# Rework of the semaphore handshakes: message-slot recycling in the gather pipeline, and start credits for the projection and segment-sum loops

A Trainium2 kernel in raw Bass, reviewed for correctness before it was run.

## The reference

~~~python
import numpy as np
import jax
import jax.numpy as jnp
def _softmax(x, axis=-1):
    return jax.nn.softmax(x, axis=axis)
def _gelu(x):
    return jax.nn.gelu(x, approximate=True)
def _silu(x):
    return jax.nn.silu(x)
def _sigmoid(x):
    return jax.nn.sigmoid(x)
def _layernorm(x, axis=-1, eps=1e-05):
    m = jnp.mean(x, axis=axis, keepdims=True)
    v = jnp.var(x, axis=axis, keepdims=True)
    return (x - m) / jnp.sqrt(v + eps)
def _scatter_add(tgt, idx, src, axis=0):
    return tgt.at[idx].add(src)
def _segment_sum(src, seg, n):
    return jax.ops.segment_sum(src, seg, n)
kernel_name = 'mk_gnn_preln_d1_gnn_r8_4a04e2'
def setup_inputs(seed: int=0):
    np.random.seed(seed)
    _w = jnp.asarray
    def _rec_inputs():
        import jax
        import jax.numpy as jnp
        _gk = jax.random.key(seed)
        x = -0.0003713 + 1 * jax.random.normal(jax.random.fold_in(_gk, 1), (12500, 128), jnp.float32)
        src = jax.random.randint(jax.random.fold_in(_gk, 2), (200000,), 0, 12500, jnp.int32)
        dst = jnp.minimum((12500 * jax.random.uniform(jax.random.fold_in(_gk, 3), (200000,)) ** 2.0).astype(jnp.int32), 99999)
        _o = jnp.argsort(dst, stable=True)
        src = src[_o]
        dst = dst[_o]
        edge_type_4 = jax.random.randint(jax.random.fold_in(_gk, 12), (200000,), 0, 4, jnp.int32)
        return (x, src, dst, edge_type_4)
    x, src, dst, edge_type_4 = _rec_inputs()
    def _L0_gnn_setup():
        import jax, jax.numpy as jnp
        import numpy as np
        N_NODES = 12500
        N_EDGES = 75000
        IN_FEATS = 128
        OUT_FEATS = 128
        N_ETYPES = 4
        key = jax.random.key(seed)
        k_x, k_ei, k_et, k_w, k_b = jax.random.split(key, 5)
        x = jax.random.normal(k_x, (N_NODES, IN_FEATS), dtype=jnp.float32)
        edge_index = jax.random.randint(k_ei, (2, N_EDGES), 0, N_NODES, dtype=jnp.int64)
        edge_types = jax.random.randint(k_et, (N_EDGES,), 0, N_ETYPES, dtype=jnp.int64)
        W = jax.random.normal(k_w, (N_ETYPES, IN_FEATS, OUT_FEATS), dtype=jnp.float32) * (1.0 / np.sqrt(IN_FEATS))
        b = jax.random.normal(k_b, (N_ETYPES, OUT_FEATS), dtype=jnp.float32) * 0.01
        return {'x': x, 'edge_index': edge_index, 'edge_types': edge_types, 'W': W, 'b': b}
    _L0_gnn_all = _L0_gnn_setup()
    _L0_gnn_in = {k: v for k, v in _L0_gnn_all.items() if k in ('W', 'b')}
    del _L0_gnn_all
    return {'x': x, 'src': src, 'dst': dst, 'edge_type_4': edge_type_4, 'L0_gnn_W': _L0_gnn_in['W'], 'L0_gnn_b': _L0_gnn_in['b']}
def reference(x, src, dst, edge_type_4, L0_gnn_W, L0_gnn_b):
    import jax
    import jax.numpy as jnp
    def _L0_gnn_ref(x, edge_index, edge_types, W, b):
        import jax, jax.numpy as jnp
        import numpy as np
        N_NODES = 12500
        N_EDGES = 75000
        IN_FEATS = 128
        OUT_FEATS = 128
        N_ETYPES = 4
        N = x.shape[0]
        src, dst = (edge_index[0], edge_index[1])
        xs = x[src]
        msgs = jnp.zeros((xs.shape[0], W.shape[2]), dtype=x.dtype)
        for i in range(W.shape[0]):
            mask = (edge_types == i)[:, None]
            msgs = msgs + jnp.where(mask, xs @ W[i] + b[i], 0.0)
        out = jax.ops.segment_sum(msgs, dst, num_segments=N)
        return out
    edge_index = jnp.stack([src, dst])
    h = jnp.maximum(_layernorm(x, axis=-1), 0.0)
    x = x + _L0_gnn_ref(h, edge_index, edge_type_4, L0_gnn_W, L0_gnn_b)
    return x
_drawn_inputs = setup_inputs
def setup_inputs(seed=0):
    import zlib
    import numpy as np
    out = dict(_drawn_inputs(seed))
    spreads = {}
    factors = {'L0_gnn_b': 2.754}
    for name, (base, spread) in spreads.items():
        noise = np.random.default_rng([zlib.crc32(name.encode()), seed]).standard_normal(out[name].shape)
        drawn = base * np.exp(spread * noise) if base else spread * noise
        out[name] = jnp.asarray(drawn.astype(out[name].dtype))
    for name, factor in factors.items():
        out[name] = (out[name] * factor).astype(out[name].dtype)
    return out
~~~

## The kernel before

This version passed the check below.

~~~python
import concourse.bass as bass
import numpy as np
from concourse import mybir
F32 = mybir.dt.float32
I32 = mybir.dt.int32
ALU = mybir.AluOpType
ACT = mybir.ActivationFunctionType
AX = mybir.AxisListType
P = 128
EPS = 1e-5
SB_TILES = 8
SLOTS = 3
GROUP = 14
def gnn_program(nc, x, src, dst, etype, w, b, out, table):
    n_nodes, d = x.shape
    n_edges = src.shape[0]
    n_types = w.shape[0]
    assert d == P
    node_tiles = -(-n_nodes // P)
    full_node_tiles = n_nodes // P
    node_tail = n_nodes - full_node_tiles * P
    edge_tiles = -(-n_edges // P)
    full_edge_tiles = n_edges // P
    edge_tail = n_edges - full_edge_tiles * P
    chunks = -(-edge_tiles // P)
    full_chunks = full_edge_tiles // P
    tail_rows = full_edge_tiles - full_chunks * P
    sb_per_chunk = P // SB_TILES
    full_sbs = edge_tiles // SB_TILES
    last_tiles = edge_tiles - full_sbs * SB_TILES
    assert full_sbs % SLOTS == 0 and last_tiles and edge_tail and node_tail
    assert node_tiles % GROUP == 0 and GROUP % 2 == 0
    groups = node_tiles // GROUP
    ydim = n_types * d
    pad_dst = node_tiles * P - 1
    assert pad_dst >= n_nodes
    def sb(name, shape, dt=F32):
        return nc.alloc_sbuf_tensor(name, shape, dt)
    def ps(name, shape):
        return nc.alloc_psum_tensor(name, shape, F32)
    def sem(name):
        return nc.alloc_semaphore(name)
    acc = sb("acc", [P, node_tiles, d])
    table_row = sb("table_row", [P, chunks, P], I32)
    dst_col = sb("dst_col", [P, chunks, P])
    ident = sb("ident", [P, P])
    node_iota = sb("node_iota", [P, P])
    tile_base = sb("tile_base", [P, node_tiles])
    src_rows = sb("src_rows", [P, chunks, P], I32)
    type_rows = sb("type_rows", [P, chunks, P], I32)
    dst_rows = sb("dst_rows", [P, chunks, P], I32)
    row_f = sb("row_f", [P, chunks, P])
    dst_f = sb("dst_f", [P, chunks, P])
    lohi = sb("lohi", [P, 2, chunks])
    lohi_sb = sb("lohi_sb", [chunks, 2, sb_per_chunk], I32)
    ranges_by_chunk = sb("ranges_by_chunk", [chunks, sb_per_chunk, 4], I32)
    ranges = sb("ranges", [1, chunks, sb_per_chunk * 4], I32)
    w_sb = sb("w_sb", [d, n_types, d])
    bias = sb("bias", [P, ydim])
    stats = sb("stats", [P, GROUP, 6])
    mean_var = sb("mean_var", [P, groups, GROUP, 2])
    std = sb("std", [P, groups, GROUP])
    rstd = sb("rstd", [P, groups, GROUP])
    shift = sb("shift", [P, groups, GROUP])
    eps = sb("eps", [P, 1])
    h = sb("h", [P, 2, d])
    h_t = sb("h_t", [P, 2, P])
    y = sb("y", [P, 2, 2, ydim])
    row_stage = sb("row_stage", [P, SLOTS, SB_TILES], I32)
    messages = sb("messages", [P, SLOTS, SB_TILES, d])
    onehot = sb("onehot", [P, SB_TILES, P])
    ps_t = ps("ps_t", [P, 2, 512])
    ps_y = ps("ps_y", [P, 2, 512])
    ps_sum = ps("ps_sum", [P, 2, 512])
    loaded_dst = sem("loaded_dst")
    loaded_src = sem("loaded_src")
    loaded_w = sem("loaded_w")
    loaded_x = [sem(f"loaded_x{g}") for g in range(groups)]
    consts = sem("consts")
    chain = sem("chain")
    pads_set = sem("pads_set")
    acc_pad_set = sem("acc_pad_set")
    rows_f_ready = sem("rows_f_ready")
    transposed = sem("transposed")
    untransposed = sem("untransposed")
    ranges_made = sem("ranges_made")
    ranges_ready = sem("ranges_ready")
    stats_ready = sem("stats_ready")
    std_ready = sem("std_ready")
    norm_ready = sem("norm_ready")
    h_ready = sem("h_ready")
    h_transposed = sem("h_transposed")
    h_t_ready = sem("h_t_ready")
    y_done = sem("y_done")
    y_ready = sem("y_ready")
    y_stored = [sem(f"y_stored{k}") for k in range(2)]
    stage_ready = sem("stage_ready")
    slot_free = [sem(f"slot_free{k}") for k in range(SLOTS)]
    gathered = [sem(f"gathered{k}") for k in range(SLOTS)]
    onehot_ready = sem("onehot_ready")
    half_free = sem("half_free")
    pair_added = sem("pair_added")
    slots_taken = sem("slots_taken")
    stored = sem("stored")
    flat_ranges = ranges[:, :, :].rearrange("p c s -> p (c s)")
    flat_rows = table_row[:, :, :].rearrange("p c t -> p (c t)")
    flat_dst = dst_col[:, :, :].rearrange("p c t -> p (c t)")
    flat_acc = acc[:, :, :].rearrange("p n f -> p (n f)")
    chunk_edges = P * P
    n_transposes = 2 * chunks + 2
    def halves(tiles):
        return (0, -(-tiles // 2)), (-(-tiles // 2), tiles)
    def load_range(eng, s):
        regs = [eng.alloc_register(f"{eng.engine.name}_{n}_{nc.next_id()}") for n in ("lo", "hi")]
        eng.reg_load(regs, flat_ranges[0:1, bass.ds(s * 4, 2)])
        return (eng.snap(regs[0], min_val=0, max_val=node_tiles - 1),
                eng.snap(regs[1], min_val=1, max_val=node_tiles), regs)
    with nc.Block() as block:
        @block.sync
        def _(sp):
            for n, (rows, dram, signal) in enumerate(((dst_rows, dst, loaded_dst), (src_rows, src, loaded_src),
                                                      (type_rows, etype, loaded_src))):
                sp.dma_start(rows[:, 0:full_chunks, :],
                             dram[0:full_chunks * chunk_edges].rearrange("(c r e) -> r c e", r=P, e=P)).then_inc(signal, 16)
                at = full_chunks * chunk_edges
                sp.wait_ge(pads_set, n + 1)
                sp.dma_start(rows[0:tail_rows, full_chunks, :],
                             dram[at:at + tail_rows * P].rearrange("(r e) -> r e", e=P)).then_inc(signal, 16)
                at += tail_rows * P
                sp.dma_start(rows[tail_rows:tail_rows + 1, full_chunks, 0:edge_tail],
                             dram[at:at + edge_tail].rearrange("(r e) -> r e", r=1)).then_inc(signal, 16)
            sp.wait_ge(ranges_made, 1)
            sp.dma_start(ranges[:, :, :], ranges_by_chunk[:, :, :].rearrange("c s k -> c (s k)")).then_inc(ranges_ready, 16)
            with sp.Fori(0, node_tiles // 4) as i:
                for k in range(2):
                    sp.wait_ge(y_ready, i * 4 + (2 * (k + 1) + 2))
                    at = i * 4 + 2 * k
                    sp.dma_start(table[bass.ds(at * P, 2 * P), :].rearrange("(n p) f -> p n f", p=P),
                                 y[:, k, :, :]).then_inc(y_stored[k], 16)
            for k in range(node_tiles % 4 // 2):
                at = node_tiles - 2
                sp.wait_ge(y_ready, node_tiles + 2)
                sp.dma_start(table[at * P:node_tiles * P, :].rearrange("(n p) f -> p n f", p=P),
                             y[:, k, :, :]).then_inc(y_stored[k], 16)
            sp.wait_ge(stored, 1)
            half = full_node_tiles // 2
            for a, z in ((0, half), (half, full_node_tiles)):
                sp.dma_start(out[a * P:z * P, :].rearrange("(n p) f -> p n f", p=P), acc[:, a:z, :]).then_inc(stored, 16)
            sp.dma_start(out[full_node_tiles * P:n_nodes, :], acc[0:node_tail, full_node_tiles, :]).then_inc(stored, 16)
            sp.wait_ge(stored, 1 + 3 * 16)
        @block.gpsimd
        def _(pool):
            pool.iota(node_iota[:, :], pattern=[[1, P]], base=0, channel_multiplier=0,
                      allow_small_or_imprecise_dtypes=True).then_inc(consts, 1)
            pool.iota(tile_base[:, :], pattern=[[P, node_tiles]], base=0, channel_multiplier=0,
                      allow_small_or_imprecise_dtypes=True).then_inc(consts, 1)
            pool.memset(ident[:, :], 0.0).then_inc(consts, 1)
            pool.wait_ge(consts, 3)
            pool.affine_select(out=ident[:, :], in_=ident[:, :], compare_op=ALU.not_equal, fill=1.0,
                               base=0, pattern=[[-1, P]], channel_multiplier=1).then_inc(consts, 1)
            pool.wait_ge(y_stored[0], 16 * (node_tiles // 4 + node_tiles % 4 // 2))
            pool.wait_ge(y_stored[1], 16 * (node_tiles // 4))
            def gather(k, tiles):
                for t in range(tiles):
                    pool.indirect_dma_start(
                        messages[:, k, t, :], None, table.rearrange("n (t f) -> (n t) f", f=d),
                        bass.IndirectOffsetOnAxis(ap=row_stage[:, k, t:t + 1], axis=0)).then_inc(gathered[k], 16)
            with pool.Fori(0, full_sbs // SLOTS) as i:
                for k in range(SLOTS):
                    pool.wait_ge(stage_ready, i * SLOTS + (k + 1))
                    pool.wait_ge(slot_free[k], i + 1)
                    pool.sem_inc(slots_taken, 1)
                    gather(k, SB_TILES)
            pool.wait_ge(stage_ready, full_sbs + 1)
            pool.wait_ge(slot_free[0], full_sbs // SLOTS + 1)
            gather(0, last_tiles)
        @block.scalar
        def _(act):
            act.dma_start(w_sb[:, :, :], w.rearrange("t i o -> i t o")).then_inc(loaded_w, 16)
            act.dma_start(bias[:, :], b.rearrange("(a t) o -> a (t o)", a=1).broadcast_to([P, ydim])).then_inc(loaded_w, 16)
            for g in range(groups):
                n = GROUP if g < groups - 1 else GROUP - 1
                act.dma_start(acc[:, g * GROUP:g * GROUP + n, :],
                              x[g * GROUP * P:(g * GROUP + n) * P, :].rearrange("(n p) f -> p n f", p=P)
                              ).then_inc(loaded_x[g], 16)
            act.wait_ge(acc_pad_set, 1)
            act.dma_start(acc[0:node_tail, full_node_tiles, :], x[full_node_tiles * P:n_nodes, :]).then_inc(loaded_x[-1], 16)
            with act.Fori(0, groups) as g:
                act.wait_ge(stats_ready, g + 1)
                nc.scalar.activation(std[:, bass.ds(g, 1), :], mean_var[:, bass.ds(g, 1), :, 1], ACT.Sqrt,
                                     bias=eps[:, 0:1]).then_inc(std_ready, 1)
                act.wait_ge(norm_ready, g + 1)
                with act.Fori(0, GROUP // 2) as i:
                    for k in range(2):
                        n = g * GROUP + i * 2 + k
                        act.wait_ge(h_transposed, n)
                        nc.scalar.activation(h[:, k, :], flat_acc[:, bass.ds(n * d, d)], ACT.Relu,
                                             bias=shift[:, bass.ds(g, 1), bass.ds(i * 2 + k, 1)],
                                             scale=rstd[:, bass.ds(g, 1), bass.ds(i * 2 + k, 1)]).then_inc(h_ready, 1)
                        act.wait_ge(h_transposed, n + 1)
                        act.wait_ge(y_done, n)
                        nc.scalar.copy(h_t[:, k, :], ps_t[:, k, 0:P]).then_inc(h_t_ready, 1)
            with act.Fori(0, full_sbs // SLOTS) as i:
                for k in range(SLOTS):
                    act.wait_ge(gathered[k], i * (16 * SB_TILES))
                    nc.scalar.copy(row_stage[:, k, :],
                                   flat_rows[:, bass.ds((i * SLOTS + k) * SB_TILES, SB_TILES)]).then_inc(stage_ready, 1)
            act.wait_ge(gathered[0], full_sbs // SLOTS * 16 * SB_TILES)
            nc.scalar.copy(row_stage[:, 0, 0:last_tiles],
                           flat_rows[:, full_sbs * SB_TILES:edge_tiles]).then_inc(stage_ready, 1)
        @block.vector
        def _(dve):
            links = [0]
            def link(ins):
                links[0] += 1
                ins.then_inc(chain, 1)
                dve.wait_ge(chain, links[0])
            nc.vector.memset(dst_rows[:, full_chunks, :], pad_dst).then_inc(pads_set, 1)
            nc.vector.memset(src_rows[:, full_chunks, :], 0).then_inc(pads_set, 1)
            nc.vector.memset(type_rows[:, full_chunks, :], 0).then_inc(pads_set, 1)
            nc.vector.memset(acc[:, full_node_tiles, :], 0.0).then_inc(acc_pad_set, 1)
            nc.vector.memset(ranges_by_chunk[:, :, :], 0)
            link(nc.vector.memset(eps[:, :], EPS))
            dve.wait_ge(loaded_dst, 3 * 16)
            nc.vector.tensor_copy(dst_f[:, :, :], dst_rows[:, :, :]).then_inc(rows_f_ready, 1)
            nc.vector.tensor_reduce(lohi[:, 0, :], dst_rows[:, :, :], AX.X, ALU.min).then_inc(rows_f_ready, 1)
            nc.vector.tensor_reduce(lohi[:, 1, :], dst_rows[:, :, :], AX.X, ALU.max).then_inc(rows_f_ready, 1)
            dve.wait_ge(loaded_src, 6 * 16)
            nc.vector.scalar_tensor_tensor(out=row_f[:, :, :], in0=src_rows[:, :, :], scalar=float(n_types),
                                           in1=type_rows[:, :, :], op0=ALU.mult, op1=ALU.add).then_inc(rows_f_ready, 1)
            for m, (op, out_) in enumerate(((ALU.min, lohi_sb[:, 0, :]), (ALU.max, lohi_sb[:, 1, :]))):
                dve.wait_ge(transposed, m + 1)
                ins = nc.vector.tensor_reduce(out_, ps_t[0:chunks, m, 0:P].rearrange("c (s t) -> c s t", t=SB_TILES),
                                              AX.X, op)
                ins.then_inc(untransposed, 1)
            dve.wait_ge(untransposed, 2)
            link(nc.vector.tensor_scalar(lohi_sb[:, :, :], lohi_sb[:, :, :], P.bit_length() - 1, None,
                                         ALU.arith_shift_right))
            nc.vector.tensor_copy(ranges_by_chunk[:, :, 0], lohi_sb[:, 0, :])
            nc.vector.tensor_scalar_add(ranges_by_chunk[:, :, 1], lohi_sb[:, 1, :], 1.0).then_inc(ranges_made, 1)
            for c in range(chunks):
                dve.wait_ge(transposed, 3 + 2 * c)
                nc.vector.tensor_copy(table_row[:, c, :], ps_t[:, 0, 0:P]).then_inc(untransposed, 1)
                dve.wait_ge(transposed, 4 + 2 * c)
                nc.vector.tensor_copy(dst_col[:, c, :], ps_t[:, 1, 0:P]).then_inc(untransposed, 1)
            dve.sem_inc(y_ready, 2)
            dve.wait_ge(loaded_w, 32)
            for g in range(groups):
                dve.wait_ge(loaded_x[g], 16 if g < groups - 1 else 32)
                for n in range(GROUP):
                    nc.vector.bn_stats(stats[:, n, :], acc[:, g * GROUP + n, :]).then_inc(chain, 1)
                links[0] += GROUP
                dve.wait_ge(chain, links[0])
                for n in range(GROUP):
                    ins = nc.vector.bn_aggr(mean_var[:, g, n, :], stats[:, n, :])
                    ins.then_inc(chain, 1)
                links[0] += GROUP
                dve.wait_ge(chain, links[0])
                dve.sem_inc(stats_ready, 1)
                dve.wait_ge(std_ready, g + 1)
                link(nc.vector.reciprocal(rstd[:, g, :], std[:, g, :]))
                nc.vector.scalar_tensor_tensor(out=shift[:, g, :], in0=mean_var[:, g, :, 0], scalar=-1.0,
                                               in1=rstd[:, g, :], op0=ALU.mult, op1=ALU.mult).then_inc(norm_ready, 1)
                for n in range(g * GROUP, (g + 1) * GROUP):
                    k = n // 2 % 2
                    dve.wait_ge(y_done, n + 2)
                    if n % 2 == 0 and n >= 4:
                        dve.wait_ge(y_stored[k], 16 * (n // 4))
                    nc.vector.tensor_tensor(y[:, k, n % 2, :], ps_y[:, n % 2, 0:ydim], bias[:, :],
                                            ALU.add).then_inc(y_ready, 1)
            q_reg = dve.alloc_register("dve_pair")
            before_reg = dve.alloc_register("dve_tile_before")
            dve.reg_mov(q_reg, 0)
            dve.reg_mov(before_reg, 0)
            dve.wait_ge(consts, 4)
            dve.wait_ge(ranges_ready, 16)
            link(nc.vector.memset(ps_sum[:, 1, 0:d], 0.0))
            def add_sums(parity, tile):
                dst_ap = flat_acc[:, bass.ds(tile * d, d)]
                return nc.vector.tensor_tensor(dst_ap, dst_ap, ps_sum[:, bass.ds(parity, 1), 0:d], ALU.add)
            def superblock(s, tiles):
                lo, hi, regs = load_range(dve, s)
                with dve.Fori(lo, hi) as j:
                    q = dve.snap(q_reg, min_val=0, max_val=1 << 20)
                    before = dve.snap(before_reg, min_val=0, max_val=node_tiles - 1)
                    for half, (a, z) in enumerate(halves(tiles)):
                        dve.wait_ge(half_free, q * 2 + (half + 1))
                        nc.vector.scalar_tensor_tensor(
                            out=onehot[:, a:z, :],
                            in0=node_iota[:, :].unsqueeze(1).broadcast_to([P, z - a, P]),
                            scalar=tile_base[:, bass.ds(j, 1)],
                            in1=flat_dst[:, bass.ds(s * SB_TILES + a, z - a)].unsqueeze(2).broadcast_to([P, z - a, P]),
                            op0=ALU.add, op1=ALU.is_equal).then_inc(onehot_ready, 1)
                    dve.wait_ge(pair_added, q)
                    dve.wait_ge(half_free, q * 2 + 2)
                    add_sums((q + 1) % 2, before).then_inc(pair_added, 1)
                    dve.reg_mov(before_reg, j)
                    dve.reg_add(q_reg, q_reg, 1)
                for r in regs:
                    dve.free_register(r)
            with dve.Fori(0, full_sbs) as s:
                superblock(s, SB_TILES)
            superblock(full_sbs, last_tiles)
            q = dve.snap(q_reg, min_val=0, max_val=1 << 20)
            dve.wait_ge(pair_added, q)
            dve.wait_ge(half_free, q * 2 + 2)
            add_sums((q + 1) % 2, dve.snap(before_reg, min_val=0, max_val=node_tiles - 1)).then_inc(stored, 1)
        @block.tensor
        def _(pe):
            pe.wait_ge(consts, 4)
            pe.wait_ge(rows_f_ready, 3)
            for m in range(2):
                nc.tensor.transpose(ps_t[0:chunks, m, 0:P], lohi[:, m, :], ident[:, :]).then_inc(transposed, 1)
            pe.wait_ge(rows_f_ready, 4)
            for c in range(chunks):
                for m, rows in enumerate((row_f, dst_f)):
                    pe.wait_ge(untransposed, 2 * c + m + 1)
                    nc.tensor.transpose(ps_t[:, m, 0:P], rows[:, c, :], ident[:, :]).then_inc(transposed, 1)
            pe.wait_ge(untransposed, n_transposes)
            pe.wait_ge(loaded_w, 32)
            def project(n, k):
                pe.wait_ge(h_t_ready, n + 1)
                pe.wait_ge(y_ready, n + 1)
                nc.tensor.matmul(ps_y[:, k, 0:ydim], h_t[:, k, :], w_sb[:, :, :].rearrange("i t o -> i (t o)"),
                                 start=True, stop=True).then_inc(y_done, 1)
            def transpose_h(n, k):
                pe.wait_ge(h_ready, n + 1)
                nc.tensor.transpose(ps_t[:, k, 0:P], h[:, k, :], ident[:, :]).then_inc(h_transposed, 1)
            pe.sem_inc(y_done, 1)
            with pe.Fori(0, node_tiles // 2) as i:
                for k in range(2):
                    n = i * 2 + k
                    transpose_h(n, k)
                    project(n, k)
            q_reg = pe.alloc_register("pe_pair")
            pe.reg_mov(q_reg, 0)
            pe.wait_ge(ranges_ready, 16)
            for k in range(SLOTS):
                pe.sem_inc(slot_free[k], 1)
            pe.sem_inc(half_free, 2)
            def superblock(s, k, tiles, needed):
                lo, hi, regs = load_range(pe, s)
                with pe.Fori(lo, hi):
                    q = pe.snap(q_reg, min_val=0, max_val=1 << 20)
                    parity = q % 2
                    pe.wait_ge(gathered[k], needed)
                    pe.wait_ge(pair_added, q)
                    for half, (a, z) in enumerate(halves(tiles)):
                        pe.wait_ge(onehot_ready, q * 2 + (half + 1))
                        for t in range(a, z):
                            ins = nc.tensor.matmul(ps_sum[:, bass.ds(parity, 1), 0:d], onehot[:, t, :],
                                                   messages[:, k, t, :], start=(t == 0), stop=(t == tiles - 1))
                        ins.then_inc(half_free, 1)
                    pe.reg_add(q_reg, q_reg, 1)
                pe.wait_ge(half_free, pe.snap(q_reg, min_val=0, max_val=1 << 20) * 2 + 2)
                pe.sem_inc(slot_free[k], 1)
                for r in regs:
                    pe.free_register(r)
            with pe.Fori(0, full_sbs // SLOTS) as i:
                for k in range(SLOTS):
                    superblock(i * SLOTS + k, k, SB_TILES, i * (16 * SB_TILES) + 16 * SB_TILES)
            superblock(full_sbs, 0, last_tiles, full_sbs // SLOTS * 16 * SB_TILES + 16 * last_tiles)
_INS = ["x", "src", "dst", "edge_type_4", "L0_gnn_W", "L0_gnn_b"]
def kernel(**inputs):
    import concourse.bacc as _bacc
    from concourse.bass_utils import run_bass_kernel_spmd as _run
    nc = _bacc.Bacc("TRN2", target_bir_lowering=False, num_devices=1)
    arrays, args = {}, []
    for name in _INS:
        a = np.ascontiguousarray(inputs[name])
        arrays[f"in_{name}"] = a
        args.append(nc.dram_tensor(f"in_{name}", a.shape, mybir.dt.from_np(a.dtype), kind="ExternalInput").ap())
    n_nodes, d = inputs["x"].shape
    n_types = inputs["L0_gnn_W"].shape[0]
    args.append(nc.dram_tensor("out", (n_nodes, d), F32, kind="ExternalOutput").ap())
    rows = -(-n_nodes // P) * P
    args.append(nc.dram_tensor("message_table", (rows, n_types * d), F32).ap())
    gnn_program(nc, *args)
    r = _run(nc, [arrays], core_ids=[0])
    return r.results[0]["out"]
~~~

## The change

The change makes the slot handshake a single chain: ScalarE waits for a message slot to be released before staging its row indices, and GpSimd then needs only the staging signal before gathering. It also gives `h_transposed`, `y_done` and `pair_added` starting credits, so every first-trip wait needs a real increment instead of passing at zero. The memset of bank 1 of the PSUM sum buffer `ps_sum` now signals `pair_added`, so the usual per-trip waits on both engines order it.

~~~diff
--- before.py
+++ after.py
@@ -167,13 +167,11 @@
                         bass.IndirectOffsetOnAxis(ap=row_stage[:, k, t:t + 1], axis=0)).then_inc(gathered[k], 16)
             with pool.Fori(0, full_sbs // SLOTS) as i:
                 for k in range(SLOTS):
                     pool.wait_ge(stage_ready, i * SLOTS + (k + 1))
-                    pool.wait_ge(slot_free[k], i + 1)
                     pool.sem_inc(slots_taken, 1)
                     gather(k, SB_TILES)
             pool.wait_ge(stage_ready, full_sbs + 1)
-            pool.wait_ge(slot_free[0], full_sbs // SLOTS + 1)
             gather(0, last_tiles)
         @block.scalar
         def _(act):
             act.dma_start(w_sb[:, :, :], w.rearrange("t i o -> i t o")).then_inc(loaded_w, 16)
@@ -192,21 +190,21 @@
                 act.wait_ge(norm_ready, g + 1)
                 with act.Fori(0, GROUP // 2) as i:
                     for k in range(2):
                         n = g * GROUP + i * 2 + k
-                        act.wait_ge(h_transposed, n)
+                        act.wait_ge(h_transposed, n + 1)
                         nc.scalar.activation(h[:, k, :], flat_acc[:, bass.ds(n * d, d)], ACT.Relu,
                                              bias=shift[:, bass.ds(g, 1), bass.ds(i * 2 + k, 1)],
                                              scale=rstd[:, bass.ds(g, 1), bass.ds(i * 2 + k, 1)]).then_inc(h_ready, 1)
-                        act.wait_ge(h_transposed, n + 1)
-                        act.wait_ge(y_done, n)
+                        act.wait_ge(h_transposed, n + 2)
+                        act.wait_ge(y_done, n + 1)
                         nc.scalar.copy(h_t[:, k, :], ps_t[:, k, 0:P]).then_inc(h_t_ready, 1)
             with act.Fori(0, full_sbs // SLOTS) as i:
                 for k in range(SLOTS):
-                    act.wait_ge(gathered[k], i * (16 * SB_TILES))
+                    act.wait_ge(slot_free[k], i + 1)
                     nc.scalar.copy(row_stage[:, k, :],
                                    flat_rows[:, bass.ds((i * SLOTS + k) * SB_TILES, SB_TILES)]).then_inc(stage_ready, 1)
-            act.wait_ge(gathered[0], full_sbs // SLOTS * 16 * SB_TILES)
+            act.wait_ge(slot_free[0], full_sbs // SLOTS + 1)
             nc.scalar.copy(row_stage[:, 0, 0:last_tiles],
                            flat_rows[:, full_sbs * SB_TILES:edge_tiles]).then_inc(stage_ready, 1)
         @block.vector
         def _(dve):
@@ -262,9 +260,9 @@
                 nc.vector.scalar_tensor_tensor(out=shift[:, g, :], in0=mean_var[:, g, :, 0], scalar=-1.0,
                                                in1=rstd[:, g, :], op0=ALU.mult, op1=ALU.mult).then_inc(norm_ready, 1)
                 for n in range(g * GROUP, (g + 1) * GROUP):
                     k = n // 2 % 2
-                    dve.wait_ge(y_done, n + 2)
+                    dve.wait_ge(y_done, n + 3)
                     if n % 2 == 0 and n >= 4:
                         dve.wait_ge(y_stored[k], 16 * (n // 4))
                     nc.vector.tensor_tensor(y[:, k, n % 2, :], ps_y[:, n % 2, 0:ydim], bias[:, :],
                                             ALU.add).then_inc(y_ready, 1)
@@ -273,9 +271,9 @@
             dve.reg_mov(q_reg, 0)
             dve.reg_mov(before_reg, 0)
             dve.wait_ge(consts, 4)
             dve.wait_ge(ranges_ready, 16)
-            link(nc.vector.memset(ps_sum[:, 1, 0:d], 0.0))
+            nc.vector.memset(ps_sum[:, 1, 0:d], 0.0).then_inc(pair_added, 1)
             def add_sums(parity, tile):
                 dst_ap = flat_acc[:, bass.ds(tile * d, d)]
                 return nc.vector.tensor_tensor(dst_ap, dst_ap, ps_sum[:, bass.ds(parity, 1), 0:d], ALU.add)
             def superblock(s, tiles):
@@ -290,9 +288,9 @@
                             in0=node_iota[:, :].unsqueeze(1).broadcast_to([P, z - a, P]),
                             scalar=tile_base[:, bass.ds(j, 1)],
                             in1=flat_dst[:, bass.ds(s * SB_TILES + a, z - a)].unsqueeze(2).broadcast_to([P, z - a, P]),
                             op0=ALU.add, op1=ALU.is_equal).then_inc(onehot_ready, 1)
-                    dve.wait_ge(pair_added, q)
+                    dve.wait_ge(pair_added, q + 1)
                     dve.wait_ge(half_free, q * 2 + 2)
                     add_sums((q + 1) % 2, before).then_inc(pair_added, 1)
                     dve.reg_mov(before_reg, j)
                     dve.reg_add(q_reg, q_reg, 1)
@@ -301,9 +299,9 @@
             with dve.Fori(0, full_sbs) as s:
                 superblock(s, SB_TILES)
             superblock(full_sbs, last_tiles)
             q = dve.snap(q_reg, min_val=0, max_val=1 << 20)
-            dve.wait_ge(pair_added, q)
+            dve.wait_ge(pair_added, q + 1)
             dve.wait_ge(half_free, q * 2 + 2)
             add_sums((q + 1) % 2, dve.snap(before_reg, min_val=0, max_val=node_tiles - 1)).then_inc(stored, 1)
         @block.tensor
         def _(pe):
@@ -325,9 +323,10 @@
                                  start=True, stop=True).then_inc(y_done, 1)
             def transpose_h(n, k):
                 pe.wait_ge(h_ready, n + 1)
                 nc.tensor.transpose(ps_t[:, k, 0:P], h[:, k, :], ident[:, :]).then_inc(h_transposed, 1)
-            pe.sem_inc(y_done, 1)
+            pe.sem_inc(h_transposed, 1)
+            pe.sem_inc(y_done, 2)
             with pe.Fori(0, node_tiles // 2) as i:
                 for k in range(2):
                     n = i * 2 + k
                     transpose_h(n, k)
@@ -343,9 +342,9 @@
                 with pe.Fori(lo, hi):
                     q = pe.snap(q_reg, min_val=0, max_val=1 << 20)
                     parity = q % 2
                     pe.wait_ge(gathered[k], needed)
-                    pe.wait_ge(pair_added, q)
+                    pe.wait_ge(pair_added, q + 1)
                     for half, (a, z) in enumerate(halves(tiles)):
                         pe.wait_ge(onehot_ready, q * 2 + (half + 1))
                         for t in range(a, z):
                             ins = nc.tensor.matmul(ps_sum[:, bass.ds(parity, 1), 0:d], onehot[:, t, :],
~~~

## The check

The check is the build for the chip, then a run in the instruction-level simulator with its race detector on. The run must end, and the outputs must be finite and agree with the reference within bounds. The ways it can end:

A. it passes
B. a data race: two accesses to the same memory (SBUF, PSUM or DRAM) that nothing orders, a PSUM bank conflict among them
C. a semaphore race: a wait that different increments can meet, or an increment or clear that is not ordered with a wait and can change what the wait sees
D. deadlock or hang: instructions wait on each other for ever, whether the build finds the cycle, the simulator stops, or the run times out
E. NaN or inf turns up in an output or on the way
F. wrong values: finite, but they differ from the reference by more than the check allows
G. a read of memory that was never written or still holds another tile's data, or an access out of bounds
H. the build refuses the kernel: no space, an operand or instruction that the hardware rules do not allow, or a check of the builder such as low-precision accumulation
I. the chip stops the program with an error

## The review, before the run

Sizes: `node_tiles` = 98, `edge_tiles` = 1563, `full_sbs` = 195, `last_tiles` = 3, `chunks` = 13, `groups` = 7. Each slot has 65 rounds, and slot 0 has one more for the tail.

**Gather slots (riskiest).** GpSimd lost `pool.wait_ge(slot_free[k], i + 1)`, and ScalarE's wait on `gathered[k]` became `act.wait_ge(slot_free[k], i + 1)`. Two buffers depend on these.
- `messages[:, k]`: PE reads it. After the tile loop PE runs `pe.wait_ge(half_free, ... * 2 + 2)`, which covers every matmul, then `pe.sem_inc(slot_free[k], 1)`. ScalarE waits on that, copies, and raises `stage_ready`. GpSimd waits `stage_ready >= i*3+k+1` before gathering, so the order is transitive.
- `row_stage[:, k]`: the previous indirect DMAs read it and ScalarE overwrites it. PE executed `pe.wait_ge(gathered[k], needed)` before releasing the slot, with `needed` = 128(i+1), the sum over all eight DMAs. That wait sits inside `Fori(lo, hi)`. Since `hi` is the maximum tile plus one and `lo` the minimum, at least one trip runs. The release therefore implies that the index reads have finished.

Counts: PE gives each slot one initial credit, so round 0 needs 1 and round i needs i superblocks finished plus 1. The tail waits for `full_sbs // SLOTS + 1` = 66, which is 1 + 65. GpSimd's tail wait is 196, met by ScalarE's last copy. `gathered[0]` ends at 65·128 + 48, exactly what PE's tail waits for. Increments for round i+1 cannot begin until PE has passed all its round-i waits.

Deadlock: PE posts the initial credits after the projection loop and before its first wait on `gathered`. ScalarE finishes its projection work before it needs them. No cycle forms.

**Projection.** `h_transposed` starts at 1.
- ScalarE's wait for n+1 before writing `h[:, k]` means n transposes are done, which includes n-2, the last reader of that half.
- The wait for n+2 before reading `ps_t` means transpose n is done.

`y_done` starts at 2.
- ScalarE's n+1 means n-1 matmuls are done, so matmul n-2 has released `h_t[:, k]`.
- VectorE's n+3 means n+1 matmuls are done, so `ps_y` for tile n is complete. At n = 97 it waits for 100 = 2 + 98.

All four match the old counts, shifted by one. The PE `sem_inc` calls are ordered before the first engine increments. Transpose 0 needs `h_ready`, which needs `h_transposed >= 1`. Matmul 0 needs `h_t_ready`, which needs `y_done >= 1`. `y_ready` and its users are unchanged.

**Segment sums.** The memset now does `.then_inc(pair_added, 1)`.
- PE at pair q waits q+1: the memset plus adds 0 to q-1. Add q-1 read bank q%2, which PE is about to overwrite.
- VectorE waits q+1 before add q, so the memset is visible at q = 0 and the previous read-modify-write of `acc` has landed for q > 0.
- The final add uses `q + 1` with q equal to the total, which is also correct.
- `half_free` starts at 2, so 2q+1 and 2q+2 still protect the `onehot` halves.
- Trip 0: PE writes bank 0, and VectorE reads zeros from bank 1 after `pair_added >= 1`.

`ps_sum` is `[P, 2, 512]` fp32, so each parity is one 2 KiB bank (the Trainium skill, "PSUM — Partial Sum Buffer"). The two engines stay in different banks. Dropping the `link` is harmless because the `pair_added` wait now orders VectorE's read after the memset, and `chain` has no later wait.

**Other checks, found safe.**
- `table_row` is complete before staging, through VectorE's later `stats_ready`.
- Table stores are covered by the `y_stored` waits of 400 and 384.
- Wait expressions such as `q + 1` are the same kind as the existing `q * 2 + ...`.
- `slots_taken` is never waited on, as before.
- Shapes, dtypes and arithmetic are unchanged.

The place deserving least trust is the reuse of `row_stage`, whose protection now passes through PE rather than a direct `gathered` wait. The chain is closed by PE's in-loop wait on `gathered[k]`.

A 0.89, B 0.03, C 0.03, D 0.02, E 0.003, F 0.01, G 0.005, H 0.01, I 0.002

Forecast: A

## The result

The version passed the check.

## Which parts matter

Each of these was run through the same check:

- the change without its part at lines 200 to 208 (from `act.wait_ge(h_transposed, n + 1)`) of the kernel before: failed with a data race ("PsumBankConflict: PSUM bank conflict (core 0): PE WRITE(ps_t) and the earlier Activation READ(ps_t) both use PSUM bank 0, partitions 0-31, and nothing orders them: the earlier instruction is Activation instruction #13 and engine PE is only synchronized with Activation instructions through #12. Two engines may not access one 2048-byte PSUM bank within the same 32-partition quadrant at the same time, reads included and whether or not their bytes overlap (here partitions 0-127 on Activation and 0-127 on PE): the bank is one single-ported RAM per partition a")
- the change without its part at lines 266 to 277 (from `dve.wait_ge(y_done, n + 2)`) of the kernel before: read memory that it had not written, or went out of bounds ("RuntimeError: Attempt to read data for psum tensor ps_y (id: 2) accessed memory that's uninitialized")
- the change without its part at lines 329 to 347 (from `pe.sem_inc(y_done, 1)`) of the kernel before: deadlocked ("DeadlockException: Deadlock detected! / simulate(): machine quiescent with 11 timeline(s) still parked — deadlock: /   core 0 I-114: parked on SemWait { wait: SyncWait { sync_type: semaphore, id: 127, ant_name: Some("y_stored0"), wait_mode: sem_ge_imm, wait_value: Some(400), wait_reg: None }, receive_overhead_ns: 8 }")

## Why

**Start credits in the projection.** The change adds `pe.sem_inc(h_transposed, 1)`, turns `pe.sem_inc(y_done, 1)` into `pe.sem_inc(y_done, 2)`, and raises every wait on those two semaphores by one. The guarantees are the same as before:
- `act.wait_ge(h_transposed, n + 2)` before `nc.scalar.copy(h_t[:, k, :], ps_t[:, k, 0:P])` means one credit plus n+1 transposes, so transpose n is done.
- `act.wait_ge(y_done, n + 1)` means, from n = 1 on, two credits plus n-1 matmuls, so matmul n-2, the previous reader of `h_t[:, k]`, is done.
- `dve.wait_ge(y_done, n + 3)` means n+1 matmuls, so `ps_y` for tile n is written. At n = 97 it needs 100 = 2 + 98.

All three are exact, with no slack. The wait before the `h` write, `act.wait_ge(h_transposed, n + 1)`, has one to spare: it guarantees n transposes, and only transpose n-2 must have released that half of `h`.

The runs show what a half-made shift does.
- **ScalarE part left out.** The copy again waits `h_transposed` for n+1, which the credit plus n transposes meets. The copy may read `ps_t` before transpose n writes it, or while it does. The detector reported that PSUM bank conflict between PE and Activation on `ps_t`.
- **VectorE part left out.** The wait for `y_done` at n = 0 is 2, which the two credits alone meet. VectorE then reads `ps_y` before any matmul, and the run stopped on an uninitialised read of `ps_y`.
- **PE part left out.** In code order, ScalarE waits for `h_transposed` to reach 1 before its first Relu, which raises `h_ready`. PE in `transpose_h` waits for `h_ready` before the transpose that would raise `h_transposed`. With no credit, each waits for the other. The printed line, a wait for `y_stored0` at 400, matches GpSimd's wait for the table and lies downstream; the other parked timelines are not printed.

**Segment sums.** The memset of bank 1 now does `.then_inc(pair_added, 1)`, and PE and VectorE wait for `q + 1`. For PE at pair q this is the memset plus adds 0 to q-1. Add q-1 reads bank q%2, which PE is about to overwrite, so the count is exact. For VectorE at q = 0 the wait orders its read of the zeros after the memset, replacing the dropped `link`. If the memset had not signalled, both engines would wait for 1 with `pair_added` at 0. The memset belonged to the VectorE part above, but that run stopped earlier on `ps_y`, so this case is not run by itself.

**Message slots.** GpSimd's own wait on `slot_free` is gone. The remaining chain runs through PE:
1. PE passes `pe.wait_ge(gathered[k], needed)`, with `needed` = 128(i+1), the sum for every gather so far in that slot.
2. PE waits on `half_free` for its last matmul, then runs `pe.sem_inc(slot_free[k], 1)`.
3. ScalarE passes `act.wait_ge(slot_free[k], i + 1)`, rewrites `row_stage` and raises `stage_ready`.
4. GpSimd waits on `stage_ready` and gathers.

Step 1 protects `row_stage`, because the old gathers have finished. Step 2 protects `messages`, because the matmuls have finished. Step 1 sits inside `pe.Fori(lo, hi)`. `hi` is the highest tile plus one, so at least one trip runs. Slot 0's tail needs 66, which is 1 + 65.

**Not settled.** The ScalarE part contained the new `slot_free` waits too, but its run stopped first on `ps_t`. The slot chain has only the full pass behind it. The changes to VectorE's own `pair_added` waits, to the wait before the `h` write and to GpSimd were not run apart.

## On a chip

No run on a chip is shown. The "PSUM — Partial Sum Buffer" page says a sequencer instruction waits only for dispatch of earlier engine work; the code meets this by having PE wait on `half_free`, which the matmuls raise, before `pe.sem_inc(slot_free[k], 1)`. The DMA page warns about several DMAs in flight on one semaphore; the code waits for their full sum, 128(i+1).

## The review in hindsight

The forecast of A was right. The deciding step was recounting each projection wait against its credits: "All four match the old counts, shifted by one." The three runs with a part left out fail where that shift is broken, which supports the counting. The slot chain was also closed properly, including the point that `Fori(lo, hi)` runs at least once.

Two smaller points. The review's "n transposes are done, which includes n-2" shows that the wait before the `h` write has one transpose to spare, but the review does not mark the other three counts as exact.

For `table_row` it relied on "VectorE's later `stats_ready`". A more direct edge was available: the copies themselves raise `untransposed`, and `pe.wait_ge(untransposed, n_transposes)` stands before PE's credits and before every `slot_free` increment that ScalarE waits on.

## What to carry to other kernels

When a semaphore gains a starting credit, list every wait on it on every engine and recompute what each one guarantees, because a credit lowers what every unchanged wait on that semaphore guarantees. Leaving one side out here gave three different failures: a PSUM conflict, an uninitialised read and a deadlock. When a direct wait is replaced by a chain through another engine, check that the middle engine really passes the old condition before it signals, and that a loop around that wait cannot run zero times.
